# Sequencer-level holds after selected semaphore waits on the Pool and Vector engines of the three-layer macaron kernel

A Trainium2 kernel in raw Bass, reviewed for correctness before it was run.

## The reference

~~~python
import numpy as np
import jax
import jax.numpy as jnp
def _softmax(x, axis=-1):
    return jax.nn.softmax(x, axis=axis)
def _gelu(x):
    return jax.nn.gelu(x, approximate=True)
def _silu(x):
    return jax.nn.silu(x)
def _sigmoid(x):
    return jax.nn.sigmoid(x)
def _layernorm(x, axis=-1, eps=1e-05):
    m = jnp.mean(x, axis=axis, keepdims=True)
    v = jnp.var(x, axis=axis, keepdims=True)
    return (x - m) / jnp.sqrt(v + eps)
def _scatter_add(tgt, idx, src, axis=0):
    return tgt.at[idx].add(src)
def _segment_sum(src, seg, n):
    return jax.ops.segment_sum(src, seg, n)
kernel_name = 'mk_macaron_d1_jaxref_r8_b4f904'
def setup_inputs(seed: int=0):
    np.random.seed(seed)
    _w = jnp.asarray
    def _L0_attn_setup():
        import jax, jax.numpy as jnp
        import numpy as np
        B_, T_, D_ = (8, 512, 128)
        def _reference_tuple_inner(u, WA, WB, WAf, WBf, w1, w2, b, Wc):
            bsz, seq_len, _ = u.shape
            xf = jnp.concatenate([u[:, :1], jnp.einsum('btd,ed->bte', u[:, 1:], WB)], axis=1)
            xb = jnp.concatenate([jnp.einsum('btd,ed->bte', u[:, 1:], WBf), u[:, -1:]], axis=1)
            gamma = jax.nn.sigmoid(xf @ w1.T + xb @ w2.T + b)
            y = gamma * (xf + xb) + (1.0 - gamma) * u
            final_output = jax.nn.sigmoid(y @ Wc.T).reshape(bsz, seq_len)
            return (y, gamma, final_output)
        key = jax.random.key(seed)
        ks = jax.random.split(key, 9)
        s = 1.0 / np.sqrt(D_)
        return {'u': jax.random.normal(ks[0], (B_, T_, D_), dtype=jnp.float32), 'WA': jax.random.uniform(ks[1], (D_, D_), jnp.float32, -s, s), 'WB': jax.random.uniform(ks[2], (D_, D_), jnp.float32, -s, s), 'WAf': jax.random.uniform(ks[3], (D_, D_), jnp.float32, -s, s), 'WBf': jax.random.uniform(ks[4], (D_, D_), jnp.float32, -s, s), 'w1': jax.random.uniform(ks[5], (1, D_), jnp.float32, -s, s), 'w2': jax.random.uniform(ks[6], (1, D_), jnp.float32, -s, s), 'b': jnp.zeros((1,), dtype=jnp.float32), 'Wc': jax.random.uniform(ks[7], (1, D_), jnp.float32, -s, s)}
    _L0_attn_in = _L0_attn_setup()
    def _L0_ffn_setup():
        import jax, jax.numpy as jnp
        import numpy as np
        TOP_K = 8
        key = jax.random.key(seed)
        ks = jax.random.split(key, 6)
        B, S, D, F, E = (2, 128, 128, 64, 64)
        x = jax.random.normal(ks[0], (B, S, D), dtype=jnp.float32)
        centroids = jax.random.normal(ks[1], (E, D), dtype=jnp.float32) * 0.05
        expert_biases = jnp.zeros((E,), dtype=jnp.float32)
        Ws_up = jax.random.normal(ks[2], (D, F), dtype=jnp.float32) / np.sqrt(D)
        Ws_down = jax.random.normal(ks[3], (F, D), dtype=jnp.float32) / np.sqrt(F)
        W_up = jax.random.normal(ks[4], (E, D, F), dtype=jnp.float32) / np.sqrt(D)
        W_down = jax.random.normal(ks[5], (E, F, D), dtype=jnp.float32) / np.sqrt(F)
        return {'x': x, 'centroids': centroids, 'expert_biases': expert_biases, 'Ws_up': Ws_up, 'Ws_down': Ws_down, 'W_up': W_up, 'W_down': W_down}
    _L0_ffn_in = _L0_ffn_setup()
    _d = {'L0_attn_u': _L0_attn_in['u'], 'L0_attn_WA': _L0_attn_in['WA'], 'L0_attn_WB': _L0_attn_in['WB'], 'L0_attn_WAf': _L0_attn_in['WAf'], 'L0_attn_WBf': _L0_attn_in['WBf'], 'L0_attn_w1': _L0_attn_in['w1'], 'L0_attn_w2': _L0_attn_in['w2'], 'L0_attn_b': _L0_attn_in['b'], 'L0_attn_Wc': _L0_attn_in['Wc'], 'L0_ffn_centroids': _L0_ffn_in['centroids'], 'L0_ffn_expert_biases': _L0_ffn_in['expert_biases'], 'L0_ffn_Ws_up': _L0_ffn_in['Ws_up'], 'L0_ffn_Ws_down': _L0_ffn_in['Ws_down'], 'L0_ffn_W_up': _L0_ffn_in['W_up'], 'L0_ffn_W_down': _L0_ffn_in['W_down']}
    _x0 = _d['L0_attn_u']
    _d['L0_attn_u'] = jax.random.normal(jax.random.fold_in(jax.random.key(seed), 1), (8, 512, 128), dtype=_x0.dtype)
    del _x0
    return _d
def reference(L0_attn_u, L0_attn_WA, L0_attn_WB, L0_attn_WAf, L0_attn_WBf, L0_attn_w1, L0_attn_w2, L0_attn_b, L0_attn_Wc, L0_ffn_centroids, L0_ffn_expert_biases, L0_ffn_Ws_up, L0_ffn_Ws_down, L0_ffn_W_up, L0_ffn_W_down):
    def _L0_attn_ref(u, WA, WB, WAf, WBf, w1, w2, b, Wc):
        import jax, jax.numpy as jnp
        import numpy as np
        B_, T_, D_ = (8, 512, 128)
        def _reference_tuple_inner(u, WA, WB, WAf, WBf, w1, w2, b, Wc):
            bsz, seq_len, _ = u.shape
            xf = jnp.concatenate([u[:, :1], jnp.einsum('btd,ed->bte', u[:, 1:], WB)], axis=1)
            xb = jnp.concatenate([jnp.einsum('btd,ed->bte', u[:, 1:], WBf), u[:, -1:]], axis=1)
            gamma = jax.nn.sigmoid(xf @ w1.T + xb @ w2.T + b)
            y = gamma * (xf + xb) + (1.0 - gamma) * u
            final_output = jax.nn.sigmoid(y @ Wc.T).reshape(bsz, seq_len)
            return (y, gamma, final_output)
        return _reference_tuple_inner(u, WA, WB, WAf, WBf, w1, w2, b, Wc)[0]
    def _L0_ffn_ref(x, centroids, expert_biases, Ws_up, Ws_down, W_up, W_down):
        import jax, jax.numpy as jnp
        import numpy as np
        TOP_K = 8
        B, S, D = x.shape
        E = centroids.shape[0]
        T = B * S
        xf = x.reshape(T, D)
        shared = jax.nn.silu(xf @ Ws_up) @ Ws_down
        aff = xf @ centroids.T
        biased = aff + expert_biases
        _, idx = jax.lax.top_k(biased, TOP_K)
        sel = jnp.take_along_axis(aff, idx, axis=1)
        w = jax.nn.sigmoid(sel)
        w = w / (jnp.sum(w, axis=-1, keepdims=True) + 1e-08)
        cw = jnp.zeros((T, E), dtype=x.dtype).at[jnp.arange(T)[:, None], idx].add(w)
        h = jax.nn.silu(jnp.einsum('td,edf->etf', xf, W_up))
        y = jnp.einsum('etf,efd->etd', h, W_down)
        routed = jnp.einsum('etd,te->td', y, cw)
        return (shared + routed).reshape(B, S, D)
    x = L0_attn_u
    x = x + 0.5 * _L0_ffn_ref(_layernorm(x, axis=-1), L0_ffn_centroids, L0_ffn_expert_biases, L0_ffn_Ws_up, L0_ffn_Ws_down, L0_ffn_W_up, L0_ffn_W_down)
    x = x + _L0_attn_ref(_layernorm(x, axis=-1), L0_attn_WA, L0_attn_WB, L0_attn_WAf, L0_attn_WBf, L0_attn_w1, L0_attn_w2, L0_attn_b, L0_attn_Wc)
    x = x + 0.5 * _L0_ffn_ref(_layernorm(x, axis=-1), L0_ffn_centroids, L0_ffn_expert_biases, L0_ffn_Ws_up, L0_ffn_Ws_down, L0_ffn_W_up, L0_ffn_W_down)
    return x
_drawn_inputs = setup_inputs
def setup_inputs(seed=0):
    import zlib
    import numpy as np
    out = dict(_drawn_inputs(seed))
    spreads = {'L0_ffn_expert_biases': (0.0, 0.1)}
    factors = {}
    for name, (base, spread) in spreads.items():
        noise = np.random.default_rng([zlib.crc32(name.encode()), seed]).standard_normal(out[name].shape)
        drawn = base * np.exp(spread * noise) if base else spread * noise
        out[name] = jnp.asarray(drawn.astype(out[name].dtype))
    for name, factor in factors.items():
        out[name] = (out[name] * factor).astype(out[name].dtype)
    return out
~~~

## The kernel before

This version failed with a semaphore race:

~~~text
SemaphoreRace: DVE (I-2097) increments semaphore 111:consts_set from 1 to 2 and is not ordered after Pool (I-111)'s wait for it >= 1, which can be met by Pool (I-109) (incremented it to 1) and also by this update: on hardware the wait may pass after either.
~~~

~~~python
from contextlib import ExitStack
import concourse.bass as bass
from concourse import mybir
B, T, D = 8, 512, 128
E, F, TOPK = 64, 64, 8
P = 128
NB = T // P
R = P // E
NJ = F // R
NSH = 2
NT = NJ + NSH
HT = T // (2 * NSH)
RING = 4
NHALF = NT // 2
AW = D + 2
AS = 256
NPIECE = 4
JP = NJ // NPIECE
LN_EPS = 1e-5
SUM_EPS = 1e-8
TAKEN = -3.0e38
class Phase:
    def __init__(self, p, q, at, prep=None, norm0=None, mid=None, norm2=None, keep=None, post=None, first=False):
        self.p, self.q, self.at, self.first = p, q, at, first
        self.prep, self.norm0, self.mid, self.norm2, self.keep, self.post = prep, norm0, mid, norm2, keep, post
PREP = ("x_t", "x_hi", "x_lo", "aff", "sig", "bias", "max", "take", "gate", "sum", "eps", "inv", "cw", "cw_t", "cw_copy")
MID = ("y_t", "x1", "u_stat", "u_aggr", "u_rstd", "u_norm", "xu", "u_t", "u_hi", "u_lo",
       "attn", "tanh", "gamma", "t1", "x2")
def slots(names, tiles):
    return dict(zip(names, tiles))
AT_FIRST = {
    **slots(("stat0", "aggr0", "rstd0", "norm0"), (1, 3, 4, 6)),
    **slots(PREP, (9, 10, 11, 14, 15, 16, 17, 18, 19, 20, 21, 22, 23, 26, 27)),
}
AT_MID_PREP = {
    "y": 4,
    **slots(MID, (6, 7, 8, 9, 9, 10, 11, 12, 13, 14, 15, 16, 16, 17, 17)),
    **slots(("stat2", "aggr2", "rstd2", "norm2"), (18, 19, 19, 20)),
    **slots(PREP, (22, 23, 23, 25, 26, 26, 27, 27, 28, 28, 29, 29, 29, 31, 32)),
}
AT_SECOND = {**AT_MID_PREP, "keep": 24, **slots(("stat0", "aggr0", "rstd0", "norm0"), (24, 25, 30, 32))}
AT_STEADY_A = {
    "y": 4, "aggr2": 0, "rstd2": 1, "norm2": 3, "y_t": 6, "out": 7,
    **slots(PREP, (8, 9, 10, 13, 14, 15, 16, 17, 18, 19, 20, 21, 21, 24, 25)),
    "keep": 11, **slots(("stat0", "aggr0", "rstd0", "norm0"), (23, 25, 26, 29)),
}
AT_STEADY_B = {
    "y": 4,
    **slots(PREP, (1, 2, 3, 6, 7, 8, 9, 10, 11, 12, 14, 15, 15, 18, 19)),
    **slots(MID, (12, 13, 14, 16, 17, 19, 20, 22, 23, 24, 27, 28, 28, 29, 31)),
    "stat2": 33,
}
AT_LAST = {"y": 4, "y_t": 6, "out": 7, "keep": 9}
def over_phases(eng, phase):
    phase(Phase(0, 0, AT_FIRST, norm0=1, prep=(0, 0, 1), first=True))
    phase(Phase(1, 1, AT_SECOND, mid=0, norm2=0, prep=(1, 2, 0), keep=0, norm0=2))
    phase(Phase(2, 0, AT_STEADY_B, prep=(1, 0, 2), mid=1))
    with eng.Fori(2, B - 1) as c:
        phase(Phase(2 * c - 1, 1, AT_STEADY_A, norm2=c - 1, post=c - 2, prep=(c, 2, c - 1), keep=c - 1, norm0=c + 1))
        phase(Phase(2 * c, 0, AT_STEADY_B, prep=(c, 0, c + 1), mid=c))
    c = B - 1
    at = {k: v for k, v in AT_STEADY_A.items() if k not in ("stat0", "aggr0", "rstd0", "norm0")}
    phase(Phase(2 * c - 1, 1, at, norm2=c - 1, post=c - 2, prep=(c, 2, c - 1), keep=c - 1))
    phase(Phase(2 * c, 0, AT_MID_PREP, mid=c, norm2=c, prep=(c, 2, c)))
    phase(Phase(2 * c + 1, 1, AT_LAST, post=c - 1, keep=c))
def build(nc, x, ident_in, cent_t, ebias, ws_up, ws_down, w_up, w_down, wb, wb_t, wbf, wbf_t, w1, w2, b_in, out):
    fp32, fp32r = mybir.dt.float32, mybir.dt.float32r
    ALU, ACT, AX = mybir.AluOpType, mybir.ActivationFunctionType, mybir.AxisListType
    ctx = ExitStack()
    with ctx:
        def sb(name, shape, dt=fp32):
            return ctx.enter_context(nc.sbuf_tensor(name, shape, dt))
        def sem(name):
            return ctx.enter_context(nc.semaphore(name))
        wu_raw, wd_raw = sb("wu_raw", [P, NJ, P]), sb("wd_raw", [P, NJ, P])
        wu_hi, wu_lo = sb("wu_hi", [P, NJ, P], fp32r), sb("wu_lo", [P, NJ, P], fp32r)
        wd_hi, wd_lo = sb("wd_hi", [P, NJ, P], fp32r), sb("wd_lo", [P, NJ, P], fp32r)
        SU, SDL, SDH = 0, 3 * F, 3 * F + D
        CE = SDH + D
        A1, A2 = CE + E, CE + E + AW
        I1, I2 = A2 + AW, A2 + 2 * AW
        SW = I2 + AW
        sm_raw = sb("sm_raw", [P, SW])
        sm_hi, sm_lo = sb("sm_hi", [P, SW], fp32r), sb("sm_lo", [P, SW], fp32r)
        wb_sb, wbf_sb = sb("wb_sb", [P, P]), sb("wbf_sb", [P, P])
        ident = sb("ident", [P, P])
        bias_b = sb("bias_b", [P, E])
        b_col, b_half = sb("b_col", [P, 1]), sb("b_half", [P, 1])
        neg_half = sb("neg_half", [P, NB])
        x_hi = [sb(f"x_hi{q}", [P, T], fp32r) for q in range(2)]
        x_lo = [sb(f"x_lo{q}", [P, T], fp32r) for q in range(2)]
        cw = [sb(f"cw{q}", [P, T]) for q in range(2)]
        gated = sb("gated", [P, RING, T])
        g_hi, g_lo = sb("g_hi", [P, RING, T], fp32r), sb("g_lo", [P, RING, T], fp32r)
        x_in, x_res = sb("x_in", [P, NB, D]), sb("x_res", [P, NB, D])
        x1, x2, x2_kept = sb("x1", [P, NB, D]), sb("x2", [P, NB, D]), sb("x2_kept", [P, NB, D])
        out_sb = sb("out_sb", [P, NB, D])
        normed = [sb(f"normed{k}", [P, NB, D]) for k in range(3)]
        xu, t1 = sb("xu", [P, NB, D]), sb("t1", [P, NB, D])
        y_sb = sb("y_sb", [P, T])
        stats = [sb(f"stats{k}", [P, NB, 6]) for k in range(3)]
        mv = [sb(f"mv{k}", [P, NB, 2]) for k in range(3)]
        var_eps = [sb(f"var_eps{k}", [P, NB]) for k in range(3)]
        rstd = [sb(f"rstd{k}", [P, NB]) for k in range(3)]
        th, gamma = sb("th", [P, NB]), sb("gamma", [P, NB])
        u_hi, u_lo = sb("u_hi", [P, T + 2], fp32r), sb("u_lo", [P, T + 2], fp32r)
        e0_hi, e0_lo = sb("e0_hi", [P, P], fp32r), sb("e0_lo", [P, P], fp32r)
        e1_hi, e1_lo = sb("e1_hi", [P, P], fp32r), sb("e1_lo", [P, P], fp32r)
        sig, biased, taken = sb("sig", [P, NB, E]), sb("biased", [P, NB, E]), sb("taken", [P, NB, E])
        top = sb("top", [P, NB, TOPK])
        w_sel, w_dup = sb("w_sel", [P, NB, E]), sb("w_dup", [P, NB, E, R])
        w_sum, w_eps, w_inv = sb("w_sum", [P, NB]), sb("w_eps", [P, NB]), sb("w_inv", [P, NB])
        up = [ctx.enter_context(nc.psum_tensor(f"up{i}", [P, T], fp32)) for i in range(RING)]
        y_ps = [ctx.enter_context(nc.psum_tensor(f"y{q}", [P, T], fp32)) for q in range(2)]
        side = ctx.enter_context(nc.psum_tensor("side", [P, 2 * T], fp32))
        side0, side1 = side[:, 0:T], side[:, T:2 * T]
        att = side[:, :].rearrange("p (n c) -> p n c", c=AS)
        side0_rows = side0.rearrange("p (n d) -> p n d", n=NB)
        small_in = [sem(f"small_in{i}") for i in range(3)]
        wu_in, wd_in = [sem(f"wu_in{i}") for i in range(NPIECE)], [sem(f"wd_in{i}") for i in range(NPIECE)]
        consts_set, v_done, sm_hi_done, sm_lo_done = (sem(s) for s in ("consts_set", "v_done", "sm_hi_done", "sm_lo_done"))
        v_copied, half_b_done = sem("v_copied"), sem("half_b_done")
        w_hi_done, w_lo_done = sem("w_hi_done"), sem("w_lo_done")
        up_done, silu_done, gate_done, hi_done = (sem(s) for s in ("up_done", "silu_done", "gate_done", "hi_done"))
        lo_done = [sem("lo_done_vector"), sem("lo_done_pool")]
        y_done, y_copied, y_turned = sem("y_done"), sem("y_copied"), sem("y_turned")
        x_in_done, x_res_done, out_stored = sem("x_in_done"), sem("x_res_done"), sem("out_stored")
        stat_done, mv_done = [sem(f"stat_done{k}") for k in range(3)], [sem(f"mv_done{k}") for k in range(3)]
        eps_done, rstd_done = [sem(f"eps_done{k}") for k in range(3)], [sem(f"rstd_done{k}") for k in range(3)]
        norm_done = [sem(f"norm_done{k}") for k in range(3)]
        def pair(name):
            return [sem(f"{name}{q}") for q in range(2)]
        x_turned, x_hi_done, x_lo_done, aff_done = pair("x_turned"), pair("x_hi_done"), pair("x_lo_done"), pair("aff_done")
        sig_done, bias_done, top_done, taken_done = pair("sig_done"), pair("bias_done"), pair("top_done"), pair("taken_done")
        sel_done, sum_done, sum_eps_done, inv_done = pair("sel_done"), pair("sum_done"), pair("sum_eps_done"), pair("inv_done")
        dup_done, cw_turned, cw_done = pair("dup_done"), pair("cw_turned"), pair("cw_done")
        x1_done, xu_done, u_turned, u_hi_done, u_lo_done = (sem(s) for s in ("x1_done", "xu_done", "u_turned", "u_hi_done", "u_lo_done"))
        att_done, tanh_done, gamma_done, t1_done = (sem(s) for s in ("att_done", "tanh_done", "gamma_done", "t1_done"))
        x2_done, kept_done, out_done = sem("x2_done"), sem("kept_done"), sem("out_done")
        norm_from = [x_in, x1, x2]
        norm_from_done = [None, x1_done, x2_done]
        def ring(q, t):
            return (NT * q + t) % RING
        def before(q, t):
            return (0, q, t) if t >= 0 else (1, 1 - q, t + NT)
        def width(t):
            return T if t < NJ else HT
        def rows(ap, n):
            return ap[:, n * P:(n + 1) * P]
        block = ctx.enter_context(nc.Block())
        @block.sync
        def _(sp):
            def rows_of(dram, c):
                return dram[bass.ds(c, 1), :, :].rearrange("o (n p) d -> p (o n) d", p=P)
            def load_x(c, wait=True):
                if wait:
                    sp.wait_ge(norm_done[0], c)
                sp.dma_start(x_in[:, :, :], rows_of(x, c)).then_inc(x_in_done, 16)
            def load_res(c, wait=True):
                if wait:
                    sp.wait_ge(x1_done, c)
                sp.dma_start(x_res[:, :, :], rows_of(x, c)).then_inc(x_res_done, 16)
            def store(c):
                sp.wait_ge(out_done, c + 1)
                sp.dma_start(rows_of(out, c), out_sb[:, :, :]).then_inc(out_stored, 16)
            load_x(0, wait=False)
            sp.dma_start(sm_raw[:, CE:CE + E], cent_t).then_inc(small_in[0], 16)
            sp.dma_start(ident[:, :], ident_in).then_inc(small_in[0], 16)
            sp.dma_start(bias_b[:, :], ebias.partition_broadcast(P)).then_inc(small_in[0], 16)
            for i in range(NPIECE):
                js = slice(i * JP, (i + 1) * JP)
                sp.dma_start(wu_raw[:, js, :], w_up[:, js, :]).then_inc(wu_in[i], 16)
            load_x(1)
            load_res(0, wait=False)
            load_x(2)
            load_res(1)
            with sp.Fori(2, B - 1) as c:
                load_x(c + 1)
                store(c - 2)
                load_res(c)
            store(B - 3)
            load_res(B - 1)
            store(B - 2)
            store(B - 1)
            sp.wait_ge(out_stored, 16 * B)
        @block.gpsimd
        def _(pool):
            def rstd_of(k, c):
                pool.wait_ge(mv_done[k], c + 1)
                nc.gpsimd.tensor_scalar_add(var_eps[k][:, :], mv[k][:, :, 1], LN_EPS).then_inc(eps_done[k], 1)
                pool.wait_ge(eps_done[k], c + 1)
                nc.gpsimd.tensor_tensor(rstd[k][:, :], var_eps[k][:, :], neg_half[:, :], ALU.pow).then_inc(rstd_done[k], 1)
            def spread(q, n):
                pool.wait_ge(inv_done[q], n + 1)
                nc.gpsimd.tensor_tensor(
                    w_dup[:, :, :, :], w_sel[:, :, :].unsqueeze(3).to_broadcast([P, NB, E, R]),
                    w_inv[:, :].unsqueeze(2).unsqueeze(3).to_broadcast([P, NB, E, R]), ALU.mult).then_inc(dup_done[q], 1)
            def low_part(ph, t):
                back, q, t = before(ph.q, t)
                i, w, n = ring(q, t), width(t), ph.p - back
                pool.wait_ge(hi_done, NT * n + t + 1)
                nc.gpsimd.tensor_tensor(g_lo[:, i, 0:w], gated[:, i, 0:w], g_hi[:, i, 0:w].bitcast(fp32),
                                        ALU.subtract).then_inc(lo_done[1], 1)
            def phase(ph):
                for t in range(NT):
                    if (t - 1) % 2 and not (ph.first and t == 0):
                        low_part(ph, t - 1)
                    for k, c in ((0, ph.norm0), (2, ph.norm2)):
                        if ph.at.get(f"rstd{k}") == t:
                            rstd_of(k, c)
                    if ph.at.get("u_rstd") == t:
                        rstd_of(1, ph.mid)
                    if ph.at.get("xu") == t:
                        pool.wait_ge(norm_done[1], ph.mid + 1)
                        nc.gpsimd.tensor_tensor(xu[:, :, :], x1[:, :, :], normed[1][:, :, :], ALU.add).then_inc(xu_done, 1)
                    if ph.at.get("gamma") == t:
                        pool.wait_ge(tanh_done, ph.mid + 1)
                        nc.gpsimd.tensor_scalar(gamma[:, :], th[:, :], 0.5, 0.5, ALU.mult, ALU.add).then_inc(gamma_done, 1)
                    if ph.at.get("keep") == t:
                        pool.wait_ge(x2_done, ph.keep + 1)
                        if ph.post is not None:
                            pool.wait_ge(out_done, ph.post + 1)
                        nc.gpsimd.tensor_copy(x2_kept[:, :, :], x2[:, :, :]).then_inc(kept_done, 1)
                    if ph.at.get("cw") == t:
                        spread(1 - ph.q, ph.prep[0])
            nc.gpsimd.memset(neg_half[:, :], -0.5).then_inc(consts_set, 1)
            pool.wait_ge(consts_set, 1)
            rstd_of(0, 0)
            spread(0, 0)
            over_phases(pool, phase)
            low_part(Phase(2 * B, 0, {}), -1)
        @block.scalar
        def _(act):
            def x_high(q, n):
                act.wait_ge(x_turned[q], n + 1)
                nc.scalar.copy(x_hi[q][:, :], side1).then_inc(x_hi_done[q], 1)
            def sigmoid(q, n):
                act.wait_ge(aff_done[q], n + 1)
                nc.scalar.activation(sig[:, :, :], side0[:, 0:NB * E].rearrange("p (n e) -> p n e", n=NB),
                                     ACT.Sigmoid).then_inc(sig_done[q], 1)
            def cw_copy(q, n):
                act.wait_ge(cw_turned[q], n + 1)
                nc.scalar.copy(cw[q][:, :], side1).then_inc(cw_done[q], 1)
            def silu(ph, t):
                q, i, w = ph.q, ring(ph.q, t), width(t)
                act.wait_ge(up_done, NT * ph.p + t + 1)
                dst = gated[:, i, 0:w] if t >= NJ and t % 2 else up[i][:, 0:w]
                nc.scalar.activation(dst, up[i][:, 0:w], ACT.Silu).then_inc(silu_done, 1)
            def high_part(ph, t):
                back, q, t = before(ph.q, t)
                i, w, n = ring(q, t), width(t), ph.p - back
                if t < NJ:
                    act.wait_ge(gate_done, NJ * n + t + 1)
                else:
                    act.wait_ge(silu_done, NT * n + t + 1)
                src = gated[:, i, 0:w] if t % 2 else up[i][:, 0:w]
                nc.scalar.copy(g_hi[:, i, 0:w], src).then_inc(hi_done, 1)
            def y_copy(p, q):
                act.wait_ge(y_done, p)
                act.wait_ge(y_turned, p - 1)
                nc.scalar.copy(y_sb[:, :], y_ps[q][:, :]).then_inc(y_copied, 1)
            def u_high(c):
                act.wait_ge(u_turned, c + 1)
                nc.scalar.copy(u_hi[:, 1:T], side1[:, 1:T])
                nc.scalar.copy(e0_hi[:, 0:1], side1[:, 0:1])
                nc.scalar.copy(e1_hi[:, P - 1:P], side1[:, T - 1:T]).then_inc(u_hi_done, 1)
            def phase(ph):
                for t in range(NT):
                    silu(ph, t)
                    if not (ph.first and t == 0):
                        high_part(ph, t - 1)
                    if ph.first and t % JP == 2 and t < NJ:
                        split_high(wd_hi, wd_raw, wd_in, t // JP)
                    if ph.at.get("y") == t:
                        y_copy(ph.p, 1 - ph.q)
                    if ph.at.get("x_hi") == t:
                        x_high(1 - ph.q, ph.prep[0])
                    if ph.at.get("sig") == t:
                        sigmoid(1 - ph.q, ph.prep[0])
                    if ph.at.get("cw_copy") == t:
                        cw_copy(1 - ph.q, ph.prep[0])
                    if ph.at.get("u_hi") == t:
                        u_high(ph.mid)
                    if ph.at.get("tanh") == t:
                        act.wait_ge(att_done, ph.mid + 1)
                        nc.scalar.activation(th[:, :].unsqueeze(2), att[:, :, D:D + 1], ACT.Tanh, bias=b_half[:, :],
                                             scale=0.5).then_inc(tanh_done, 1)
            def split_high(hi, raw, arrived, i):
                js = slice(i * JP, (i + 1) * JP)
                act.wait_ge(arrived[i], 16)
                nc.scalar.copy(hi[:, js, :], raw[:, js, :]).then_inc(w_hi_done, 1)
            act.dma_start(sm_raw[:, SU + F:SU + 2 * F], ws_up).then_inc(small_in[1], 16)
            act.dma_start(sm_raw[0:F, SDL:SDL + D], ws_down).then_inc(small_in[1], 16)
            act.dma_start(sm_raw[F:P, SDH:SDH + D], ws_down).then_inc(small_in[1], 16)
            act.dma_start(sm_raw[:, A1:A1 + D], wb_t).then_inc(small_in[1], 16)
            act.dma_start(sm_raw[:, A2:A2 + D], wbf_t).then_inc(small_in[1], 16)
            act.dma_start(sm_raw[:, I1:I1 + D], ident_in).then_inc(small_in[1], 16)
            act.dma_start(sm_raw[:, I2:I2 + D], ident_in).then_inc(small_in[1], 16)
            act.wait_ge(consts_set, 2)
            act.dma_start(sm_raw[:, I1 + D:I1 + D + 1], w1).then_inc(small_in[2], 16)
            act.dma_start(sm_raw[:, I2 + D:I2 + D + 1], w2).then_inc(small_in[2], 16)
            act.dma_start(wb_sb[:, :], wb).then_inc(small_in[2], 16)
            act.dma_start(wbf_sb[:, :], wbf).then_inc(small_in[2], 16)
            act.dma_start(b_col[:, :], b_in.partition_broadcast(P)).then_inc(small_in[2], 16)
            for i in range(NPIECE):
                js = slice(i * JP, (i + 1) * JP)
                act.dma_start(wd_raw[:, js, :], w_down[:, js, :]).then_inc(wd_in[i], 16)
            act.wait_ge(small_in[0], 48)
            nc.scalar.copy(sm_hi[:, CE:CE + E], sm_raw[:, CE:CE + E]).then_inc(sm_hi_done, 1)
            x_high(0, 0)
            sigmoid(0, 0)
            for i in range(NPIECE):
                split_high(wu_hi, wu_raw, wu_in, i)
            act.wait_ge(v_copied, 2)
            nc.scalar.copy(sm_hi[:, 0:CE], sm_raw[:, 0:CE])
            nc.scalar.copy(sm_hi[:, A1:SW], sm_raw[:, A1:SW]).then_inc(sm_hi_done, 1)
            cw_copy(0, 0)
            over_phases(act, phase)
            high_part(Phase(2 * B, 0, {}), -1)
            y_copy(2 * B, 1)
        @block.vector
        def _(dve):
            def stat(k, c):
                if k == 0:
                    dve.wait_ge(x_in_done, 16 * (c + 1))
                else:
                    dve.wait_ge(norm_from_done[k], c + 1)
                for n in range(NB):
                    last = nc.vector.bn_stats(stats[k][:, n, :], norm_from[k][:, n, :])
                last.then_inc(stat_done[k], 1)
            def aggr(k, c):
                dve.wait_ge(stat_done[k], c + 1)
                for n in range(NB):
                    last = nc.vector.bn_aggr(mv[k][:, n, :], stats[k][:, n, :])
                last.then_inc(mv_done[k], 1)
            def norm(k, c):
                dve.wait_ge(rstd_done[k], c + 1)
                for n in range(NB):
                    last = nc.vector.tensor_scalar(normed[k][:, n, :], norm_from[k][:, n, :], mv[k][:, n, 0:1],
                                                   rstd[k][:, n:n + 1], ALU.subtract, ALU.mult)
                last.then_inc(norm_done[k], 1)
            def x_low(q, n):
                dve.wait_ge(x_hi_done[q], n + 1)
                nc.vector.tensor_tensor(x_lo[q][:, :], side1, x_hi[q][:, :].bitcast(fp32), ALU.subtract).then_inc(x_lo_done[q], 1)
            def add_bias(q, n):
                dve.wait_ge(sig_done[q], n + 1)
                nc.vector.tensor_tensor(biased[:, :, :], side0[:, 0:NB * E].rearrange("p (n e) -> p n e", n=NB),
                                        bias_b[:, :].unsqueeze(1).to_broadcast([P, NB, E]), ALU.add).then_inc(bias_done[q], 1)
            def find_top(q, n):
                dve.wait_ge(bias_done[q], n + 1)
                for m in range(NB):
                    last = nc.vector.max(top[:, m, :], biased[:, m, :])
                last.then_inc(top_done[q], 1)
            def take_top(q, n):
                dve.wait_ge(top_done[q], n + 1)
                for m in range(NB):
                    last = nc.vector.match_replace(taken[:, m, :], top[:, m, :], biased[:, m, :], TAKEN)
                last.then_inc(taken_done[q], 1)
            def select(q, n):
                dve.wait_ge(taken_done[q], n + 1)
                nc.vector.scalar_tensor_tensor(w_sel[:, :, :], taken[:, :, :], TAKEN, sig[:, :, :],
                                               ALU.is_equal, ALU.mult).then_inc(sel_done[q], 1)
            def sum_up(q, n):
                dve.wait_ge(sel_done[q], n + 1)
                nc.vector.reduce_sum(w_sum[:, :], w_sel[:, :, :], axis=AX.X).then_inc(sum_done[q], 1)
            def add_eps(q, n):
                dve.wait_ge(sum_done[q], n + 1)
                nc.vector.tensor_scalar_add(w_eps[:, :], w_sum[:, :], SUM_EPS).then_inc(sum_eps_done[q], 1)
            def invert(q, n):
                dve.wait_ge(sum_eps_done[q], n + 1)
                nc.vector.reciprocal(w_inv[:, :], w_eps[:, :]).then_inc(inv_done[q], 1)
            def gate(ph, t):
                i = ring(ph.q, t)
                dve.wait_ge(silu_done, NT * ph.p + t + 1)
                nc.vector.tensor_tensor(gated[:, i, :] if t % 2 else up[i][:, :], up[i][:, :], cw[ph.q][:, :],
                                        ALU.mult).then_inc(gate_done, 1)
            def low_part(ph, t):
                back, q, t = before(ph.q, t)
                i, w, n = ring(q, t), width(t), ph.p - back
                dve.wait_ge(hi_done, NT * n + t + 1)
                nc.vector.tensor_tensor(g_lo[:, i, 0:w], up[i][:, 0:w], g_hi[:, i, 0:w].bitcast(fp32),
                                        ALU.subtract).then_inc(lo_done[0], 1)
            def split_low(lo, raw, hi, i, n):
                js = slice(i * JP, (i + 1) * JP)
                dve.wait_ge(w_hi_done, n)
                nc.vector.tensor_tensor(lo[:, js, :], raw[:, js, :], hi[:, js, :].bitcast(fp32),
                                        ALU.subtract).then_inc(w_lo_done, 1)
            def u_low(c):
                dve.wait_ge(u_hi_done, c + 1)
                for lo, hi, a, b, s in ((u_lo, u_hi, 1, T, 1), (e0_lo, e0_hi, 0, 1, 0), (e1_lo, e1_hi, P - 1, P, T - 1)):
                    last = nc.vector.tensor_tensor(lo[:, a:b], side1[:, s:s + b - a], hi[:, a:b].bitcast(fp32), ALU.subtract)
                last.then_inc(u_lo_done, 1)
            def last_sum(p, c):
                dve.wait_ge(y_turned, p)
                dve.wait_ge(kept_done, c + 1)
                dve.wait_ge(out_stored, 16 * c)
                nc.vector.scalar_tensor_tensor(out_sb[:, :, :], side0_rows, 0.5, x2_kept[:, :, :],
                                               ALU.mult, ALU.add).then_inc(out_done, 1)
            def phase(ph):
                q = 1 - ph.q
                n = ph.prep[0] if ph.prep else None
                for t in range(NT):
                    if t == 0:
                        use = ph.p // 2 if isinstance(ph.p, int) else (ph.p - ph.q) // 2
                        dve.wait_ge(cw_done[ph.q], use + 1)
                    if t < NJ:
                        gate(ph, t)
                    if t % 2 and not (ph.first and t == 0):
                        low_part(ph, t - 1)
                    if ph.first and t % JP == 3 and t < NJ:
                        split_low(wd_lo, wd_raw, wd_hi, t // JP, NPIECE + t // JP + 1)
                    for k, c in ((0, ph.norm0), (2, ph.norm2 if ph.norm2 is not None else ph.mid)):
                        if ph.at.get(f"stat{k}") == t:
                            stat(k, c)
                        if ph.at.get(f"aggr{k}") == t:
                            aggr(k, c)
                        if ph.at.get(f"norm{k}") == t:
                            norm(k, c)
                    for name, step in (("x_lo", x_low), ("bias", add_bias), ("max", find_top), ("take", take_top),
                                       ("gate", select), ("sum", sum_up), ("eps", add_eps), ("inv", invert)):
                        if ph.at.get(name) == t:
                            step(q, n)
                    if ph.at.get("x1") == t:
                        dve.wait_ge(y_turned, ph.p)
                        dve.wait_ge(x_res_done, 16 * (ph.mid + 1))
                        nc.vector.scalar_tensor_tensor(x1[:, :, :], side0_rows, 0.5, x_res[:, :, :],
                                                       ALU.mult, ALU.add).then_inc(x1_done, 1)
                    if ph.at.get("u_stat") == t:
                        stat(1, ph.mid)
                    if ph.at.get("u_aggr") == t:
                        aggr(1, ph.mid)
                    if ph.at.get("u_norm") == t:
                        norm(1, ph.mid)
                    if ph.at.get("u_lo") == t:
                        u_low(ph.mid)
                    if ph.at.get("t1") == t:
                        dve.wait_ge(tanh_done, ph.mid + 1)
                        nc.vector.tensor_tensor(t1[:, :, :], att[:, :, 0:D], normed[1][:, :, :],
                                                ALU.subtract).then_inc(t1_done, 1)
                    if ph.at.get("x2") == t:
                        dve.wait_ge(t1_done, ph.mid + 1)
                        dve.wait_ge(gamma_done, ph.mid + 1)
                        dve.wait_ge(xu_done, ph.mid + 1)
                        dve.wait_ge(kept_done, ph.mid)
                        for m in range(NB):
                            last = nc.vector.scalar_tensor_tensor(x2[:, m, :], t1[:, m, :], gamma[:, m:m + 1], xu[:, m, :],
                                                                  ALU.mult, ALU.add)
                        last.then_inc(x2_done, 1)
                    if ph.at.get("out") == t:
                        last_sum(ph.p, ph.post)
            nc.vector.memset(sm_raw[:, SU:SU + F], 0.0)
            nc.vector.memset(sm_raw[:, SU + 2 * F:SU + 3 * F], 0.0)
            nc.vector.memset(sm_raw[F:P, SDL:SDL + D], 0.0)
            nc.vector.memset(sm_raw[0:F, SDH:SDH + D], 0.0)
            nc.vector.memset(sm_raw[:, I1 + D:I1 + AW], 0.0)
            nc.vector.memset(sm_raw[:, I2 + D:I2 + AW], 0.0)
            for edge in (u_hi, u_lo):
                nc.vector.memset(edge[:, 0:1].bitcast(fp32), 0.0)
                nc.vector.memset(edge[:, T:T + 2].bitcast(fp32), 0.0)
            for edge in (e0_hi, e0_lo, e1_hi, e1_lo):
                last = nc.vector.memset(edge[:, :].bitcast(fp32), 0.0)
            last.then_inc(consts_set, 1)
            stat(0, 0)
            aggr(0, 0)
            norm(0, 0)
            dve.wait_ge(sm_hi_done, 1)
            nc.vector.tensor_tensor(sm_lo[:, CE:CE + E], sm_raw[:, CE:CE + E], sm_hi[:, CE:CE + E].bitcast(fp32),
                                    ALU.subtract).then_inc(sm_lo_done, 1)
            x_low(0, 0)
            add_bias(0, 0)
            find_top(0, 0)
            take_top(0, 0)
            select(0, 0)
            sum_up(0, 0)
            add_eps(0, 0)
            invert(0, 0)
            for i in range(NPIECE):
                split_low(wu_lo, wu_raw, wu_hi, i, i + 1)
            dve.wait_ge(small_in[2], 80)
            nc.vector.tensor_scalar_mul(b_half[:, :], b_col[:, :], 0.5).then_inc(half_b_done, 1)
            dve.wait_ge(v_done, 1)
            nc.vector.tensor_copy(sm_raw[:, A1 + D:A1 + AW], side0[:, 256:258]).then_inc(v_copied, 1)
            nc.vector.tensor_copy(sm_raw[:, A2 + D:A2 + AW], side0[:, 258:260]).then_inc(v_copied, 1)
            dve.wait_ge(sm_hi_done, 2)
            nc.vector.tensor_tensor(sm_lo[:, 0:CE], sm_raw[:, 0:CE], sm_hi[:, 0:CE].bitcast(fp32), ALU.subtract)
            nc.vector.tensor_tensor(sm_lo[:, A1:SW], sm_raw[:, A1:SW], sm_hi[:, A1:SW].bitcast(fp32),
                                    ALU.subtract).then_inc(sm_lo_done, 1)
            over_phases(dve, phase)
            last_sum(2 * B, B - 1)
        @block.tensor
        def _(pe):
            def split_product(o, a, b, start, stop):
                nc.tensor.matmul(o, a[0], b[0], start=start, stop=False)
                nc.tensor.matmul(o, a[0], b[1], start=False, stop=False)
                return nc.tensor.matmul(o, a[1], b[0], start=False, stop=stop)
            def small(a, b):
                return sm_hi[:, a:b], sm_lo[:, a:b]
            def turn(dst, src):
                for n in range(NB):
                    last = nc.tensor.transpose(rows(dst, n), src(n), ident[:, :])
                return last
            def turn_x(q, n, k, c):
                pe.wait_ge(norm_done[k], c + 1)
                turn(side1, lambda m: normed[k][:, m, :]).then_inc(x_turned[q], 1)
            def affinities(q, n):
                pe.wait_ge(x_lo_done[q], n + 1)
                for m in range(NB):
                    last = split_product(side0[:, m * E:(m + 1) * E], (rows(x_hi[q], m), rows(x_lo[q], m)),
                                         small(CE, CE + E), True, True)
                last.then_inc(aff_done[q], 1)
            def turn_cw(q, n):
                pe.wait_ge(dup_done[q], n + 1)
                turn(side1, lambda m: w_dup[:, m, :, :].rearrange("p e r -> p (e r)")).then_inc(cw_turned[q], 1)
            def turn_y(p):
                pe.wait_ge(y_copied, p)
                turn(side0, lambda m: rows(y_sb, m)).then_inc(y_turned, 1)
            def attention(c):
                pe.wait_ge(u_lo_done, c + 1)
                for m in range(NB):
                    o, a = att[:, m, 0:AW], m * P
                    edge = m in (0, NB - 1)
                    split_product(o, (u_hi[:, a:a + P], u_lo[:, a:a + P]), small(A1, A1 + AW), True, False)
                    last = split_product(o, (u_hi[:, a + 1:a + 1 + P], u_lo[:, a + 1:a + 1 + P]),
                                         small(A2, A2 + AW), False, not edge)
                    if m == 0:
                        last = split_product(o, (e0_hi[:, :], e0_lo[:, :]), small(I1, I1 + AW), False, True)
                    if m == NB - 1:
                        last = split_product(o, (e1_hi[:, :], e1_lo[:, :]), small(I2, I2 + AW), False, True)
                last.then_inc(att_done, 1)
            def up_product(ph, t):
                q, o = ph.q, up[ring(ph.q, t)]
                if t < NJ:
                    last = split_product(o[:, :], (wu_hi[:, t, :], wu_lo[:, t, :]), (x_hi[q][:, :], x_lo[q][:, :]), True, True)
                else:
                    for h in range(2):
                        s = SU + F * (1 - h)
                        a = ((t - NJ) * 2 + h) * HT
                        last = split_product(o[:, 0:HT], small(s, s + P), (x_hi[q][:, a:a + HT], x_lo[q][:, a:a + HT]), h == 0, h == 1)
                last.then_inc(up_done, 1)
            def down_product(ph, t):
                back, q, t = before(ph.q, t)
                i, w, n = ring(q, t), width(t), ph.p - back
                pe.wait_ge(lo_done[t % 2], NHALF * n + t // 2 + 1)
                g = (g_hi[:, i, 0:w], g_lo[:, i, 0:w])
                if t < NJ:
                    split_product(y_ps[q][:, :], (wd_hi[:, t, :], wd_lo[:, t, :]), g, t == 0, False)
                    return
                for h in range(2):
                    s, a = (SDL, SDH)[h], ((t - NJ) * 2 + h) * HT
                    last = split_product(y_ps[q][:, a:a + HT], small(s, s + D), g, False, t == NT - 1 and h == 1)
                if t == NT - 1:
                    last.then_inc(y_done, 1)
            def phase(ph):
                q = 1 - ph.q
                for t in range(NT):
                    if not (ph.first and t < RING):
                        down_product(ph, t - RING)
                    if ph.first and t < NJ and t % JP == 0:
                        pe.wait_ge(w_lo_done, t // JP + 1)
                    if ph.first and t < NJ and t % JP == RING - 1:
                        pe.wait_ge(w_lo_done, NPIECE + t // JP + 1)
                    if t == 0:
                        use = ph.p // 2 if isinstance(ph.p, int) else (ph.p - ph.q) // 2
                        pe.wait_ge(x_lo_done[ph.q], use + 1)
                    up_product(ph, t)
                    if ph.at.get("x_t") == t:
                        if ph.mid is None or ph.norm2 is None:
                            prev = ph.prep[0] if ph.q else ph.prep[0]
                            pe.wait_ge(cw_done[ph.q], (prev if ph.q else prev) + (0 if ph.q else 1))
                        turn_x(q, *ph.prep)
                    if ph.at.get("aff") == t:
                        if ph.post is not None:
                            pe.wait_ge(out_done, ph.post + 1)
                        affinities(q, ph.prep[0])
                    if ph.at.get("y_t") == t:
                        if ph.mid is not None and ph.norm2 is None:
                            pe.wait_ge(bias_done[q], ph.prep[0] + 1)
                        turn_y(ph.p)
                    if ph.at.get("cw_t") == t:
                        turn_cw(q, ph.prep[0])
                    if ph.at.get("u_t") == t:
                        if ph.norm2 is None:
                            pe.wait_ge(cw_done[q], ph.prep[0] + 1)
                        else:
                            pe.wait_ge(cw_done[ph.q], ph.p // 2 + 1)
                        pe.wait_ge(norm_done[1], ph.mid + 1)
                        turn(side1, lambda m: normed[1][:, m, :]).then_inc(u_turned, 1)
                    if ph.at.get("attn") == t:
                        attention(ph.mid)
            pe.wait_ge(small_in[0], 48)
            turn_x(0, 0, 0, 0)
            pe.wait_ge(sm_lo_done, 1)
            affinities(0, 0)
            pe.wait_ge(small_in[2], 80)
            pe.wait_ge(bias_done[0], 1)
            nc.tensor.matmul(side0[:, 256:258], wb_sb[:, :], sm_raw[:, I1 + D:I1 + AW], start=True, stop=True)
            nc.tensor.matmul(side0[:, 258:260], wbf_sb[:, :], sm_raw[:, I2 + D:I2 + AW], start=True, stop=True).then_inc(v_done, 1)
            turn_cw(0, 0)
            pe.wait_ge(sm_lo_done, 2)
            over_phases(pe, phase)
            for t in range(NT, NT + RING):
                down_product(Phase(2 * B - 1, 1, {}), t - RING)
            pe.wait_ge(out_done, B - 1)
            turn_y(2 * B)
def kernel(L0_attn_u, L0_attn_WA, L0_attn_WB, L0_attn_WAf, L0_attn_WBf, L0_attn_w1, L0_attn_w2, L0_attn_b, L0_attn_Wc,
           L0_ffn_centroids, L0_ffn_expert_biases, L0_ffn_Ws_up, L0_ffn_Ws_down, L0_ffn_W_up, L0_ffn_W_down):
    import numpy as np
    import concourse.bacc as bacc
    from concourse.bass_utils import run_bass_kernel_spmd
    def lay(a):
        return np.ascontiguousarray(a)
    WB, WBf = np.asarray(L0_attn_WB), np.asarray(L0_attn_WBf)
    w_up = np.asarray(L0_ffn_W_up).reshape(E, D, NJ, R).transpose(1, 2, 0, 3).reshape(D, NJ, P)
    w_down = np.asarray(L0_ffn_W_down).reshape(E, NJ, R, D).transpose(0, 2, 1, 3).reshape(P, NJ, D)
    arrays = {
        "x": lay(L0_attn_u), "ident": np.eye(P, dtype=np.float32), "cent_t": lay(np.asarray(L0_ffn_centroids).T),
        "ebias": lay(L0_ffn_expert_biases), "ws_up": lay(L0_ffn_Ws_up), "ws_down": lay(L0_ffn_Ws_down),
        "w_up": lay(w_up), "w_down": lay(w_down), "wb": lay(WB), "wb_t": lay(WB.T), "wbf": lay(WBf), "wbf_t": lay(WBf.T),
        "w1": lay(np.asarray(L0_attn_w1).reshape(D, 1)), "w2": lay(np.asarray(L0_attn_w2).reshape(D, 1)),
        "b": lay(L0_attn_b),
    }
    nc = bacc.Bacc("TRN2", target_bir_lowering=False, num_devices=1)
    args = [nc.dram_tensor(f"in_{k}", a.shape, mybir.dt.from_np(a.dtype), kind="ExternalInput").ap() for k, a in arrays.items()]
    out = nc.dram_tensor("out_0", (B, T, D), mybir.dt.float32, kind="ExternalOutput").ap()
    build(nc, *args, out)
    r = run_bass_kernel_spmd(nc, [{f"in_{k}": a for k, a in arrays.items()}], core_ids=[0])
    return r.results[0]["out_0"]
~~~

## The change

The change adds a helper, `hold`, that waits on a semaphore and then has the same engine's sequencer increment a new semaphore, `held`, so that the wait stands apart from the compute instruction behind it. It is applied where an engine is about to read a result it depends on: `bn_aggr`, the top-8 search and its `match_replace` on Vector, and the variance step and the `x2_kept` copy on Pool. In the `keep` step the `out_done` wait now comes first, so the hold on `x2_done` sits directly before the copy. The arithmetic, buffers and schedule are unchanged.

~~~diff
--- before.py
+++ after.py
@@ -136,16 +136,20 @@
         dup_done, cw_turned, cw_done = pair("dup_done"), pair("cw_turned"), pair("cw_done")
         x1_done, xu_done, u_turned, u_hi_done, u_lo_done = (sem(s) for s in ("x1_done", "xu_done", "u_turned", "u_hi_done", "u_lo_done"))
         att_done, tanh_done, gamma_done, t1_done = (sem(s) for s in ("att_done", "tanh_done", "gamma_done", "t1_done"))
         x2_done, kept_done, out_done = sem("x2_done"), sem("kept_done"), sem("out_done")
+        held = sem("held")
         norm_from = [x_in, x1, x2]
         norm_from_done = [None, x1_done, x2_done]
         def ring(q, t):
             return (NT * q + t) % RING
         def before(q, t):
             return (0, q, t) if t >= 0 else (1, 1 - q, t + NT)
         def width(t):
             return T if t < NJ else HT
+        def hold(eng, s, value):
+            eng.wait_ge(s, value)
+            eng.sem_inc(held, 1)
         def rows(ap, n):
             return ap[:, n * P:(n + 1) * P]
         block = ctx.enter_context(nc.Block())
         @block.sync
@@ -185,9 +189,9 @@
             sp.wait_ge(out_stored, 16 * B)
         @block.gpsimd
         def _(pool):
             def rstd_of(k, c):
-                pool.wait_ge(mv_done[k], c + 1)
+                hold(pool, mv_done[k], c + 1)
                 nc.gpsimd.tensor_scalar_add(var_eps[k][:, :], mv[k][:, :, 1], LN_EPS).then_inc(eps_done[k], 1)
                 pool.wait_ge(eps_done[k], c + 1)
                 nc.gpsimd.tensor_tensor(rstd[k][:, :], var_eps[k][:, :], neg_half[:, :], ALU.pow).then_inc(rstd_done[k], 1)
             def spread(q, n):
@@ -216,11 +220,11 @@
                     if ph.at.get("gamma") == t:
                         pool.wait_ge(tanh_done, ph.mid + 1)
                         nc.gpsimd.tensor_scalar(gamma[:, :], th[:, :], 0.5, 0.5, ALU.mult, ALU.add).then_inc(gamma_done, 1)
                     if ph.at.get("keep") == t:
-                        pool.wait_ge(x2_done, ph.keep + 1)
                         if ph.post is not None:
                             pool.wait_ge(out_done, ph.post + 1)
+                        hold(pool, x2_done, ph.keep + 1)
                         nc.gpsimd.tensor_copy(x2_kept[:, :, :], x2[:, :, :]).then_inc(kept_done, 1)
                     if ph.at.get("cw") == t:
                         spread(1 - ph.q, ph.prep[0])
             nc.gpsimd.memset(neg_half[:, :], -0.5).then_inc(consts_set, 1)
@@ -328,9 +332,9 @@
                 for n in range(NB):
                     last = nc.vector.bn_stats(stats[k][:, n, :], norm_from[k][:, n, :])
                 last.then_inc(stat_done[k], 1)
             def aggr(k, c):
-                dve.wait_ge(stat_done[k], c + 1)
+                hold(dve, stat_done[k], c + 1)
                 for n in range(NB):
                     last = nc.vector.bn_aggr(mv[k][:, n, :], stats[k][:, n, :])
                 last.then_inc(mv_done[k], 1)
             def norm(k, c):
@@ -346,14 +350,14 @@
                 dve.wait_ge(sig_done[q], n + 1)
                 nc.vector.tensor_tensor(biased[:, :, :], side0[:, 0:NB * E].rearrange("p (n e) -> p n e", n=NB),
                                         bias_b[:, :].unsqueeze(1).to_broadcast([P, NB, E]), ALU.add).then_inc(bias_done[q], 1)
             def find_top(q, n):
-                dve.wait_ge(bias_done[q], n + 1)
+                hold(dve, bias_done[q], n + 1)
                 for m in range(NB):
                     last = nc.vector.max(top[:, m, :], biased[:, m, :])
                 last.then_inc(top_done[q], 1)
             def take_top(q, n):
-                dve.wait_ge(top_done[q], n + 1)
+                hold(dve, top_done[q], n + 1)
                 for m in range(NB):
                     last = nc.vector.match_replace(taken[:, m, :], top[:, m, :], biased[:, m, :], TAKEN)
                 last.then_inc(taken_done[q], 1)
             def select(q, n):
~~~

## The check

The check is the build for the chip, then a run in the instruction-level simulator with its race detector on. The run must end, and the outputs must be finite and agree with the reference within bounds. The ways it can end:

A. it passes
B. a data race: two accesses to the same memory (SBUF, PSUM or DRAM) that nothing orders, a PSUM bank conflict among them
C. a semaphore race: a wait that different increments can meet, or an increment or clear that is not ordered with a wait and can change what the wait sees
D. deadlock or hang: instructions wait on each other for ever, whether the build finds the cycle, the simulator stops, or the run times out
E. NaN or inf turns up in an output or on the way
F. wrong values: finite, but they differ from the reference by more than the check allows
G. a read of memory that was never written or still holds another tile's data, or an access out of bounds
H. the build refuses the kernel: no space, an operand or instruction that the hardware rules do not allow, or a check of the builder such as low-precision accumulation
I. the chip stops the program with an error

## The review, before the run

**`consts_set` (highest risk).** The earlier version was stopped by a semaphore race here, so the first question is whether its lines changed. Three places use it:
- Pool: `nc.gpsimd.memset(neg_half[:, :], -0.5).then_inc(consts_set, 1)`, then `pool.wait_ge(consts_set, 1)`.
- Vector: after its opening memsets, `last.then_inc(consts_set, 1)`.
- Scalar: `act.wait_ge(consts_set, 2)`.

The diff edits none of them; Pool's memset appears only as context.

Pool's wait means "`neg_half` is written". Two engines raise the count from 0, so a value of 1 can come from Pool's memset or from Vector's last edge memset. If Vector's arrives first, the wait passes without Pool's own memset being complete.

Something that ordered Vector's increment after Pool's wait would remove the ambiguity. Vector's program starts with memsets and has no wait before that increment. Its first wait is in `stat(0, 0)`, on `x_in_done`. Its first wait on Pool's work is `dve.wait_ge(rstd_done[k], c + 1)` in `norm(0, 0)`, later still. Nothing orders the two.

The new code cannot supply that edge. Vector's first `hold` is in `aggr(0, 0)`, after the increment. Pool's first is in `rstd_of(0, 0)`, after its `consts_set` wait. Nobody waits on `held`, so it orders nothing across engines. Up to the reported point the code of both programs is the same, and the same report is expected.

Scalar's wait for 2 is sound, since it needs both increments. A separate semaphore for `neg_half` would remove the ambiguity.

**`held`.** Its increments are 24 from `aggr`, 16 each from `find_top` and `take_top`, 24 from `rstd_of` and 8 from `keep`, 88 in all. With no waiter there is no ambiguous wait. It is the 89th declared semaphore. The tool message numbers the twelfth, `consts_set`, 111, so declaration order puts `held` near 188, below 256.

**Order of waits in `keep`.** The same two conditions are awaited, with `out_done` now first. In `AT_STEADY_A`, `out` is at tile 7 and `keep` at 11; in `AT_LAST` they are at 7 and 9. Vector's `last_sum` needs only the previous `kept_done`, so the swap closes no cycle. Copies run for c = 0, 1..5 in the loop, 6 and 7, eight in total, matching the final `kept_done` wait of 8.

**Loop counts.** `Fori(2, B - 1)` makes five trips. Preparations number 1 + 3 + 10 + 2 = 16, eight per parity, which fits `n + 1` on `bias_done[q]` and `top_done[q]`. `norm0` runs eight times. Safe.

**DMA semaphores.** `small_in[0]` is awaited only at 48, its full total, and `small_in[2]` only at 80, likewise. `load_x` from c = 1 on waits for `norm_done[0]`, and `load_res` from c = 1 on waits for `x1_done`, so in-flight loads do not share a count ambiguously. Safe.

**Space and banks.** PSUM holds four `up` banks, two `y` banks and two for `side`, eight in all. SBUF comes to about 185 KiB per partition, under the roughly 208 KiB usable figure of the Trainium skill's "SBUF — State Buffer". The earlier version already built and reached the race detector.

**Numerics and layouts.** No operand, shape or dtype changes. Selection uses `TAKEN` equality, and products use three-term high/low splits. Nothing in the diff can alter values.

**Remaining doubt.** `eng.sem_inc(held, 1)` is the only new call form, and a build refusal there would come before the simulator. Nothing in the code suggests one.

The place that deserves the least trust is the pair `then_inc(consts_set, 1)` on Pool and on Vector, against `pool.wait_ge(consts_set, 1)`.

Chances: A 2%, B 2%, C 91%, D 1%, E 0.5%, F 0.5%, G 0.5%, H 2%, I 0.5%.

Forecast: C

## The result

The version failed with a semaphore race.

~~~text
SemaphoreRace: Pool (I-112) waits for semaphore $111 consts_set >= 1, which can be met by Pool (I-109) (incremented it to 1) and also by DVE (I-2113) (incremented it to 2): on hardware the wait may pass after either.
~~~

## The repair

A later version passed the same check. Against the failing version:

~~~diff
--- before.py
+++ after.py
@@ -137,7 +137,7 @@
         x1_done, xu_done, u_turned, u_hi_done, u_lo_done = (sem(s) for s in ("x1_done", "xu_done", "u_turned", "u_hi_done", "u_lo_done"))
         att_done, tanh_done, gamma_done, t1_done = (sem(s) for s in ("att_done", "tanh_done", "gamma_done", "t1_done"))
         x2_done, kept_done, out_done = sem("x2_done"), sem("kept_done"), sem("out_done")
-        held = sem("held")
+        held, power_set = sem("held"), sem("power_set")
         norm_from = [x_in, x1, x2]
         norm_from_done = [None, x1_done, x2_done]
         def ring(q, t):
@@ -218,7 +218,7 @@
                         pool.wait_ge(norm_done[1], ph.mid + 1)
                         nc.gpsimd.tensor_tensor(xu[:, :, :], x1[:, :, :], normed[1][:, :, :], ALU.add).then_inc(xu_done, 1)
                     if ph.at.get("gamma") == t:
-                        pool.wait_ge(tanh_done, ph.mid + 1)
+                        hold(pool, tanh_done, ph.mid + 1)
                         nc.gpsimd.tensor_scalar(gamma[:, :], th[:, :], 0.5, 0.5, ALU.mult, ALU.add).then_inc(gamma_done, 1)
                     if ph.at.get("keep") == t:
                         if ph.post is not None:
@@ -227,8 +227,8 @@
                         nc.gpsimd.tensor_copy(x2_kept[:, :, :], x2[:, :, :]).then_inc(kept_done, 1)
                     if ph.at.get("cw") == t:
                         spread(1 - ph.q, ph.prep[0])
-            nc.gpsimd.memset(neg_half[:, :], -0.5).then_inc(consts_set, 1)
-            pool.wait_ge(consts_set, 1)
+            nc.gpsimd.memset(neg_half[:, :], -0.5).then_inc(power_set, 1)
+            pool.wait_ge(power_set, 1)
             rstd_of(0, 0)
             spread(0, 0)
             over_phases(pool, phase)
@@ -300,7 +300,7 @@
             act.dma_start(sm_raw[:, A2:A2 + D], wbf_t).then_inc(small_in[1], 16)
             act.dma_start(sm_raw[:, I1:I1 + D], ident_in).then_inc(small_in[1], 16)
             act.dma_start(sm_raw[:, I2:I2 + D], ident_in).then_inc(small_in[1], 16)
-            act.wait_ge(consts_set, 2)
+            act.wait_ge(consts_set, 1)
             act.dma_start(sm_raw[:, I1 + D:I1 + D + 1], w1).then_inc(small_in[2], 16)
             act.dma_start(sm_raw[:, I2 + D:I2 + D + 1], w2).then_inc(small_in[2], 16)
             act.dma_start(wb_sb[:, :], wb).then_inc(small_in[2], 16)
@@ -557,12 +557,12 @@
             def phase(ph):
                 q = 1 - ph.q
                 for t in range(NT):
+                    if ph.first and t % JP == RING and t < NJ:
+                        pe.wait_ge(w_lo_done, NPIECE + t // JP + 1)
                     if not (ph.first and t < RING):
                         down_product(ph, t - RING)
                     if ph.first and t < NJ and t % JP == 0:
                         pe.wait_ge(w_lo_done, t // JP + 1)
-                    if ph.first and t < NJ and t % JP == RING - 1:
-                        pe.wait_ge(w_lo_done, NPIECE + t // JP + 1)
                     if t == 0:
                         use = ph.p // 2 if isinstance(ph.p, int) else (ph.p - ph.q) // 2
                         pe.wait_ge(x_lo_done[ph.q], use + 1)
~~~

## Which parts matter

Each of these was run through the same check:

- the repair without its part at lines 221 to 221 (from `pool.wait_ge(tanh_done, ph.mid + 1)`) of the failing version: passed the check
- the repair without its part at lines 303 to 303 (from `act.wait_ge(consts_set, 2)`) of the failing version: deadlocked ("DeadlockException: Deadlock detected! / simulate(): machine quiescent with 11 timeline(s) still parked — deadlock: /   core 0 I-117: parked on SemWait { wait: SyncWait { sync_type: semaphore, id: 168, ant_name: Some("inv_done0"), wait_mode: sem_ge_imm, wait_value: Some(1), wait_reg: None }, receive_overhead_ns: 35 }")
- the repair without its part at lines 560 to 560 (from `if not (ph.first and t < RING):`) of the failing version: read memory that it had not written, or went out of bounds ("RuntimeError: Attempt to read data for sbuf tensor wd_hi (id: 10) accessed memory that's uninitialized")
- the repair without its part at lines 564 to 565 (from `if ph.first and t < NJ and t % JP == RING - 1:`) of the failing version: deadlocked ("DeadlockException: Deadlock detected! / simulate(): machine quiescent with 27 timeline(s) still parked — deadlock: /   core 0 I-121: parked on SemWait { wait: SyncWait { sync_type: semaphore, id: 122, ant_name: Some("hi_done"), wait_mode: sem_ge_imm, wait_value: Some(4), wait_reg: None }, receive_overhead_ns: 35 }")
- only the part of the repair at lines 140 to 140 (from `held = sem("held")`) of the failing version: failed with a semaphore race, as before
- only the part of the repair at lines 221 to 221 (from `pool.wait_ge(tanh_done, ph.mid + 1)`) of the failing version: failed with a semaphore race, as before

## Why

**Fault.** One semaphore counts two unrelated events, and one wait needs a particular one of them. Pool executes `nc.gpsimd.memset(neg_half[:, :], -0.5).then_inc(consts_set, 1)` and then `pool.wait_ge(consts_set, 1)`. Vector ends its opening memsets with `last.then_inc(consts_set, 1)`. The count starts at 0, so whichever increment lands first makes it 1 and satisfies Pool's wait.

Pool's wait is meant to say that `neg_half` is written. Vector reaches its increment without any wait before it, and its first wait on Pool's work, on `rstd_done` in `norm(0, 0)`, comes later. So nothing places Vector's increment after Pool's wait. In the simulated order Pool's memset made the count 1 and Vector's made it 2. The message names both, as I-109 and I-2113, because the wait could be met by either. The earlier report described the same pair from the increment's side. The change added `hold` elsewhere and touched none of these lines; nobody waits on `held`.

**What cures it.** The repair declares `power_set`, and Pool's memset and wait both move to it. `consts_set` and `power_set` then have one incrementing engine each, so this is a cure and not a silencing. Scalar's `act.wait_ge(consts_set, 2)` must drop to 1, because only Vector's increment remains. Without that part the run deadlocked. Scalar's wait for 2 comes in code order before its first `sm_hi` copy, `x_high(0, 0)` and `sigmoid(0, 0)`. Scalar never reaches them, and Pool stays at `spread(0, 0)` on `inv_done0`, as the tool shows.

**A second fault behind it.** The TensorE parts have nothing to do with the race, but the pass needs them. In the failing version, take tile 3 of the first phase:
- TensorE waits for `w_lo_done` >= 4 + 0 + 1 = 5, and only then issues `up_product(ph, 3)`.
- Scalar's `silu(ph, 3)` waits for that product's `up_done`.
- Vector runs `gate(ph, 3)`, which waits for that `silu_done`, and only later `split_low(wd_lo, ...)`, which raises `w_lo_done` from 4 to 5.

TensorE therefore waits for Vector, and Vector, through Scalar, waits for TensorE. The run that kept the old wait deadlocked, with an instruction parked on `hi_done` >= 4, which agrees with tile 3 never finishing. The repair waits at tile 4, before `down_product` first reads `wd_hi` and `wd_lo`; `up_product(ph, 3)` is then already issued. Removing the old wait without adding the new one made the run read uninitialised `wd_hi`.

**What does not matter.** The `hold` on `tanh_done` can be left out; that run passed. Alone, it left the race, and so did the declaration line alone.

**Not settled.** No run shows the repair without the two Pool lines, or the race cure without both TensorE parts; by the cycle above the latter should deadlock (not run). No run shows whether the `hold` calls already in the failing version are needed.

## On a chip

Harm from the race itself looks unlikely: Pool reads `neg_half` only after further waits on `mv_done` and `eps_done`, and the Trainium skill's "GPSIMD Engine Reference" says that each core serves its own 16 partitions and starts an instruction when it has finished its share of the previous one. That is an inference from the code and that page, and no chip run is shown. The separate TensorE wait at tile 3 is a real cycle in the code and would be expected to hang a chip too.

## The review in hindsight

The forecast was right, and the deciding step was to check whether the diff touched the lines behind the earlier report: "The diff edits none of them; Pool's memset appears only as context." It then closed the remaining escape by noting that no engine waits on `held`, so the new increments order nothing across engines. It also named the main cure, a separate semaphore for `neg_half`.

There is one real gap. The only deadlock argument concerns the reordered waits in `keep`, and `w_lo_done` is never walked. Following the first phase at tile 3 would have shown TensorE's wait for 5 in front of `up_product(ph, t)`, with the fifth increment behind `gate(ph, t)` on Vector. The gap does not affect the forecast, since the race is reported first. But "A separate semaphore for `neg_half` would remove the ambiguity" fixes the race alone; it leaves that cycle, and it omits that Scalar's wait must fall from 2 to 1.

## What to carry to other kernels

When a semaphore race is reported, list every engine and every DMA that increments that semaphore; where there is more than one, check for each wait short of the full count whether an increment it does not mean can come in time to meet it. A new semaphore that nobody waits on orders nothing between engines. When an increment moves to a new semaphore, recount every remaining wait on the old one, as Scalar's wait for 2 shows. A race report can also hide a later deadlock, so walk each first-phase wait against the position of the increment it needs, and place a wait directly before the first read it protects.
